# A change to a kernel

A Trainium2 kernel in raw Bass. Each change is traced through the code before it is run; then its result is given, and at the end why.

## The inputs

From the reference program:

~~~python
kernel_name = 'mk_seq_postln_d1_jaxref_r4_906d6c'
~~~

The reference program's inputs, by name, type and shape:

~~~text
L0_attn_x: float32 [8, 512, 256]
L0_attn_W_in: float32 [256, 768]
L0_attn_b_in: float32 [768]
L0_attn_short_w: float32 [768, 3]
L0_attn_short_b: float32 [768]
L0_attn_W1: float32 [3, 64]
L0_attn_b1: float32 [64]
L0_attn_f1: float32 [64]
L0_attn_W2: float32 [64, 64]
L0_attn_b2: float32 [64]
L0_attn_f2: float32 [64]
L0_attn_W3: float32 [64, 256]
L0_attn_b3: float32 [256]
L0_attn_filter_bias: float32 [256]
L0_attn_W_out: float32 [256, 256]
L0_attn_b_out: float32 [256]
L0_ffn_gate_w: float32 [16, 256]
L0_ffn_w1: float32 [16, 128, 256]
L0_ffn_w3: float32 [16, 128, 256]
L0_ffn_w2: float32 [16, 256, 128]
L0_ffn_sw1: float32 [128, 256]
L0_ffn_sw3: float32 [128, 256]
L0_ffn_sw2: float32 [256, 128]
~~~

## The kernel

This version passes the check below. Parts that the changes do not touch are left out, as marked.

~~~python
from contextlib import ExitStack
import numpy as np
import concourse.bass as bass
from concourse import mybir
F32 = mybir.dt.float32
F32R = mybir.dt.float32r
BF16 = mybir.dt.bfloat16
I32 = mybir.dt.int32
U32 = mybir.dt.uint32
ALU = mybir.AluOpType
ACT = mybir.ActivationFunctionType
AXX = mybir.AxisListType.X
P = 128
B, L, D = 8, 512, 256
TT = L // P
# ... lines 16 to 20 left out
E, TOPK, HID = 16, 4, 128
PARTS = TOPK + 1
NTOK = B * L
ROW = D + 2
UNROLL = 8
AT_H, AT_A, AT_Y = 2, 4, 5
PAIRS = UNROLL // 2
RING = UNROLL
CUTS = (3, 5, 6, 7)
NCLASS = len(CUTS) + 2
def most_tiles(batches):
    return -(-((batches * L * TOPK + E * (P - 1)) // P) // UNROLL) * UNROLL
NTILE = most_tiles(B)
NTURN, NTURN2 = NTILE // UNROLL, most_tiles(CUTS[-1]) // UNROLL
SPLIT = 2
TURN_B = B - 3
NSUM = NTURN - SPLIT * (TURN_B - 1)
UNITS = UNROLL * TURN_B
TFULL = (CUTS[0] * L * TOPK - E * (P - 1)) // P // UNROLL
GTILE = [(B - 2) * L * TOPK // P // UNROLL * UNROLL]
GTILE.append(NTILE - GTILE[0])
SPARE = NTILE - B * L * TOPK // P
# ... lines 43 to 49 left out
GROUPS = (range(8), range(8, TT * TOPK))
END_GROUPS = (GROUPS, tuple(range(n, n + TOPK) for n in range(0, TT * TOPK, TOPK)))
NPAD = (E + SPARE) * P
# ... lines 53 to 56 left out
def shape_constants():
# ... lines 58 to 73 left out
    dest = (P * np.arange(TT)[None, :, None] + p[:, None, None]) * PARTS + np.arange(TOPK)[None, None, :]
    pad = np.zeros((NPAD, ROW), np.float32)
    pad[:, ROW - 1] = NTOK * PARTS + np.arange(NPAD)
# ... lines 77 to 80 left out
    return {
# ... lines 82 to 89 left out
        "c_dest": dest.reshape(P, TT * TOPK).astype(np.float32),
# ... lines 91 to 93 left out
def after(eng, sem, value):
    if not isinstance(value, int) or value > 0:
        eng.wait_ge(sem, value)
# ... lines 97 to 100 left out
def build(nc, io, out):
    ctx = ExitStack()
    with ctx:
        def sb(name, shape, dt=F32):
            return ctx.enter_context(nc.sbuf_tensor(name, shape, dt))
        def sem(name):
            return ctx.enter_context(nc.semaphore(name))
        rows_d = nc.dram_tensor("expert_rows", [NROWS, ROW], F32, kind="Internal").ap()
        parts_d = nc.dram_tensor("token_parts", [NTOK * PARTS + NPAD, D], F32, kind="Internal").ap()
# ... lines 110 to 124 left out
        dest = sb("dest", [P, TT * TOPK])
# ... lines 126 to 142 left out
        row = sb("row", [P, TT, TOPK, ROW])
# ... lines 144 to 151 left out
        onehot = sb("onehot", [P, TT, TOPK, E])
# ... lines 153 to 156 left out
        slot = [sb(f"slot{q}", [P, TT * TOPK], U32) for q in range(2)]
        aT = sb("aT", [P, L])
        acc = sb("acc", [P, TT, D])
# ... lines 160 to 174 left out
        past = temp[:, 2 * SEG:4 * SEG].rearrange("p (a n) -> p a n", a=2)
        move = temp[:, 4 * SEG:5 * SEG]
        cnt_i = temp[:, 5 * SEG:6 * SEG].rearrange("p (k e) -> p k e", e=E).bitcast(I32)
        tab_f = temp[:, 6 * SEG:6 * SEG + 2]
        tab_col = [sb(f"tab_col{g}", [P, 2], I32) for g in range(2)]
        tab_row = sb("tab_row", [1, NTILE], I32)
        tab_e = sb("tab_e", [1, 2 * AT_Y + NTILE + 2 * UNROLL], I32)
        pad_row = sb("pad_row", [1, E], I32)
        with ExitStack() as half:
            def ab_(name, shape, dt=F32):
                return half.enter_context(nc.sbuf_tensor(name, shape, dt))
            def as_read(name, shape):
                with nc.sbuf_tensor(name, shape, F32) as place:
                    return place
            w_in_hi = ab_("w_in_hi", [P, DC, 3 * D], F32R)
            w_in = as_read("w_in", [P, DC, 3 * D])
            w_in_lo = ab_("w_in_lo", [P, DC, 3 * D], F32R)
            xT_hi = ab_("xT_hi", [P, DC, L], F32R)
            xT = as_read("xT", [P, DC, L])
            xT_lo = ab_("xT_lo", [P, DC, L], F32R)
            ups = ab_("ups", [P, UC, L + 2])
            up = [ups[:, n, :] for n in range(UC)]
            spec = ab_("spec", [P, NF, 2, 2 * D])
            even = ab_("even", [P, NF, 2 * D])
            V = ab_("V", [P, 2, 2 * D])
            x1c = ab_("x1c", [P, DC, L])
            vc = ab_("vc", [P, DC, L])
            zt = ab_("zt", [P, TT, D])
            prod = ab_("prod", [P, 2, 2, 2 * D])
            prodA, prodB = prod[:, 0, :, :], prod[:, 1, :, :]
            x0 = [ab_(f"x0_{q}", [P, DC, L]) for q in range(2)]
            Y = ab_("Y", [P, 2, 2, 2 * D])
            mats = ab_("mats", [P, TT + 2, L])
            fwd, inv = mats[:, 0:TT, :], mats[:, TT:, :]
            yx = ab_("yx", [P, DC, L])
            taps = ab_("taps", [P, DC, L])
        w13_lo = sb("w13_lo", [P, W13], F32R)
        w2_lo = sb("w2_lo", [P, W2], F32R)
        xt = sb("xt", [P, RING, ROW])
        goes = sb("goes", [P, 2 * UNROLL], I32)
        tail = sb("tail", [P, 2 * UNROLL, ROW - D])
        ty = sb("ty", [P, UNROLL, D])
        ta = sb("ta", [P, 2, 2, HID])
        tsl = sb("tsl", [P, 2, 2, HID])
        xtT_hi = sb("xtT_hi", [P, PAIRS, 2, DC, P], F32R)
        xtT_lo = sb("xtT_lo", [P, PAIRS, 2, DC, P], F32R)
        taT_hi = sb("taT_hi", [P, 2, 2, P], F32R)
        taT_lo = sb("taT_lo", [P, 2, 2, P], F32R)
        row_last = sb("row_last", [P, TT, TOPK, ROW])
        later = row_last[:, :, :, :].rearrange("p t k r -> p (t k r)")
# ... lines 225 to 230 stand in the diff
        ld_net, ld_net2, ld_decay, ld_ident, ld_win, ld_chan, ld_fwd, ld_inv, ld_out, ld_ffn, ld_moe, ld_route, ld_dump = (
            sem(n) for n in ("ld_net", "ld_net2", "ld_decay", "ld_ident", "ld_win", "ld_chan", "ld_fwd", "ld_inv", "ld_out",
                             "ld_ffn", "ld_moe", "ld_route", "ld_dump"))
        ld_xT, ld_xhi, pool_xlo = sem("ld_xT"), sem("ld_xhi"), sem("pool_xlo")
        first_hi, first_lo = sem("first_hi"), sem("first_lo")
        ld_xtok = sem("ld_xtok")
        ln_bn, ln_mv, ln_sd, ln_rstd, ln_nmr, sum_var = (
            sem(n) for n in ("ln_bn", "ln_mv", "ln_sd", "ln_rstd", "ln_nmr", "sum_var"))
        ld_bias = sem("ld_bias")
        k_mm, k_arg, k_sin, k_filt, k_fwd, k_even, k_sum, zeroed = (
            sem(n) for n in ("k_mm", "k_arg", "k_sin", "k_filt", "k_fwd", "k_even", "k_sum", "zeroed"))
        pe_u, pe_fwd, pe_y, pe_x1T, pe_gate, pe_h, pe_zT, pe_o, pe_sh, pe_rank = (
            sem(n) for n in ("pe_u", "pe_fwd", "pe_y", "pe_x1T", "pe_gate", "pe_h", "pe_zT", "pe_o",
                             "pe_sh", "pe_rank"))
        act_u, act_s, act_even, act_x1T, act_exp, act_silu, act_zT, act_x1, act_row = (
            sem(n) for n in ("act_u", "act_s", "act_even", "act_x1T", "act_exp", "act_silu", "act_zT", "act_x1", "act_row"))
        dve_V, dve_mul, dve_prod, dve_Y, dve_conv, dve_z, dve_y, dve_lg, dve_aT, dve_top, dve_r, dve_acc, dve_slot, dve_row = (
            sem(n) for n in ("dve_V", "dve_mul", "dve_prod", "dve_Y", "dve_conv", "dve_z", "dve_y", "dve_lg", "dve_aT", "dve_top",
                             "dve_r", "dve_acc", "dve_slot", "dve_row"))
        x0_sum, pool_seen, dve_seen = (sem(n) for n in ("x0_sum", "pool_seen", "dve_seen"))
        act_tap = sem("act_tap")
        tri_made = sem("tri_made")
        scattered = [sem(f"scattered{half}") for half in range(2)]
        stored = [sem(f"stored{q}") for q in range(2)]
        cut_made, tabled, pad_made, padded, tab_made, tab_ready = (
            sem(n) for n in ("cut_made", "tabled", "pad_made", "padded", "tab_made", "tab_ready"))
        ld_xt = [sem(f"ld_xt{q}") for q in range(RING)]
        t_xT, t_h, t_aT, t_y = (sem(n) for n in ("t_xT", "t_h", "t_aT", "t_y"))
        t_xhi, t_xlo, t_sl, t_a, t_ahi, t_alo, t_yc, t_goes, t_tail = (
            sem(n) for n in ("t_xhi", "t_xlo", "t_sl", "t_a", "t_ahi", "t_alo", "t_yc", "t_goes", "t_tail"))
        ld_w13 = [sem(f"ld_w13_{n}") for n in range(NPART)]
        ld_w2, lo_made = sem("ld_w2"), sem("lo_made")
        res_out = [sem(f"res_out{u}") for u in range(UNROLL)]
        ld_last = [sem(f"ld_last{t}") for t in range(TT)]
        f_add, f_root, f_ob, end_stored = (sem(n) for n in ("f_add", "f_root", "f_ob", "end_stored"))
# ... lines 266 to 271 stand in the diff
        ZEROED = 10 + UC
        HALF_ROWS = 16 * TT * TOPK // 2
        ORDER = [4, 5, 2, 3, 0, 1]
        VC = 2 * DC
        CONV_DONE = (3, 4, 7, 8)
        SUMS = ((2, 3), (7, 6))
        SPREAD = E // UNROLL
        LAST_B = TURN_B + 1
        END_B = B - 1
        ACC_STORED = (B // 2, B // 2 - 1)
        END_HALF = TT // 2
        FREE = (NTURN - 2) * PAIRS
        block = ctx.enter_context(nc.Block())
        def batches(eng, body, first=3, end=B - 1):
            for i in range(first):
                body(i, i % 2, i // 2)
            with eng.Fori((first + 1) // 2, (end + 1) // 2) as h:
                body(2 * h - 1, 1, h - 1)
                body(2 * h, 0, h)
            for i in range(end, B + 1):
# ... lines 292 to 303 stand in the diff
            return 12 * b + 3 * t
        def is0(i):
            return isinstance(i, int) and i == 0
        def is1(i):
            return isinstance(i, int) and i == 1
        def has_next(i):
            return not (isinstance(i, int) and i >= B - 1)
        def two_next(i):
            return not (isinstance(i, int) and i >= B - 2)
        def is_end(i):
            return isinstance(i, int) and i == B - 1
        def has_this(i):
            return not (isinstance(i, int) and i == B)
        def x1_bank(i, c):
            if is_end(i):
                return c
            return 4 + c if has_this(i) else 6 + c
        def zT_bank(i):
            return 4 if is0(i) else 6
        def row_of(i):
            return row_last if isinstance(i, int) and i == B - 1 else row
        def tiles(eng, turn, first, between=None, last=None, end=None):
            def group(g, q, h, sums=False):
                for j in range(PAIRS):
                    turn(g, j, q, h)
                    if sums:
                        step, steps = (g - NSUM) * PAIRS + j, (NTURN - NSUM) * PAIRS
                        for n in range(UNITS * step // steps, UNITS * (step + 1) // steps):
                            b = n // UNROLL
                            last(b, b % 2, b // 2, n % UNROLL)
            for g in range(first):
                group(g, g % 2, g // 2)
                if between:
                    between(g)
            for g in range(first, NSUM):
                group(g, g % 2, g // 2)
            for g in range(NSUM, NTURN):
                group(g, g % 2, g // 2, True)
            for j in range(AT_Y):
                g = NTURN + j // PAIRS
                turn(g, j % PAIRS, g % 2, g // 2)
            for b in (TURN_B, LAST_B):
                for u in range(UNROLL):
                    last(b, b % 2, b // 2, u)
            end()
        def back(g, j, q, h, d):
            n = (d - j + PAIRS - 1) // PAIRS
            if n > 0:
                g, j, q, h = g - n, j - d + n * PAIRS, (q - n) % 2, h + (q - n) // 2 if (q - n) // 2 else h
            else:
                j = j - d
            if isinstance(g, int) and not 0 <= g < NTURN:
                return None
            return g, j, q, h, g * PAIRS + j
        @block.sync
        def _(sp):
            bias = io["b_out"].partition_broadcast(P).unsqueeze(1).broadcast_to([P, TT, D])
            for dst, name in ((pe, "c_pe"), (fw1, "W1"), (fpar[:, :], "fpar")):
                sp.dma_start(dst, io[name]).then_inc(ld_net, 16)
# ... lines 363 to 378 left out
            for dst, name in ((eidx, "c_eidx"), (base0, "c_base"), (dest, "c_dest"), (tile_at, "c_tile")):
                sp.dma_start(dst[:, :], io[name]).then_inc(ld_route, 16)
# ... lines 381 to 383 left out
            def load_w13(n):
                k = E // NPART
                sp.dma_start(w13_lo[:, n * PART:(n + 1) * PART].bitcast(F32).rearrange("p (e c n) -> p e c n", e=k, c=DC),
# ... lines 387 to 394 left out
            def body(i, q, h):
                if two_next(i):
                    load_xT(i + 2)
                if isinstance(i, int) and i == 2:
                    sp.dma_start(rows_d[E * REGION:, :], io["c_pad"][E * P:, :]).then_inc(ld_dump, 16)
                if isinstance(i, int) and i == LAST_B + 1:
# ... lines 401 to 406 left out
                                 io["w2"].rearrange("e h d -> h e d")).then_inc(ld_w2, 16)
                    table_row(0)
                if has_next(i):
                    sp.wait_ge(dve_r, 2 * (i + 1))
                    sp.dma_start(xtok[:, :, :], bias).then_inc(ld_bias, 16)
                if isinstance(i, int) and i == LAST_B:
                    sp.wait_ge(pe_u, UC * B)
                    for n in range(NPART // 2):
                        load_w13(n)
            load_xT(1)
            batches(sp, body, 3, B - 3)
            sp.wait_ge(ld_dump, 16)
            for half in range(2):
                sp.wait_ge(scattered[half], HALF_ROWS * CUTS[0])
            sp.wait_ge(tab_ready, 32)
            sp.wait_ge(dve_r, 2 * B)
            first_row, pad_at, calls = [], [], []
            def turn(g, j, q, h):
                if not back(g, j, q, h, 0):
                    return
                if j == 0:
                    calls.append(g)
                    first_row[:] = load_several(sp, tab_row[0:1, bass.ds(g * UNROLL, UNROLL)], UNROLL,
                                                f"row{len(calls)}", NROWS - P)
                after(sp, t_tail, g * PAIRS + j + 1 - PAIRS)
                for u in (2 * j, 2 * j + 1):
                    sp.dma_start(xt[:, u, :], rows_d[bass.ds(first_row[u], P), :]).then_inc(ld_xt[u], 16)
            def pads():
                sp.wait_ge(pad_made, 1)
                for half in range(SPREAD):
                    at = load_several(sp, pad_row[0:1, half * UNROLL:(half + 1) * UNROLL], UNROLL, f"pad{half}", NROWS - P)
                    for u in range(UNROLL):
                        pad(half * UNROLL + u, at[u])
            def between(g):
                if g == 1:
                    pads()
                if g == 2:
                    table_row(1)
                if g == TFULL - 1:
                    sp.wait_ge(tab_ready, 64)
                    for half in range(2):
                        sp.wait_ge(scattered[half], HALF_ROWS * B)
                    sp.wait_ge(padded, 16 * E)
            def last(b, q, h, u):
                if u == 1:
                    if b == 0:
                        for n in range(2):
                            sp.wait_ge(stored[n], 16 * ACC_STORED[n])
                    if b in (0,) + CUTS:
                        for n in range(UNROLL):
                            sp.wait_ge(res_out[n], 16 * (most_tiles(min(c for c in CUTS if c > b)) // UNROLL))
# ... lines 458 to 466 stand in the diff
                    sp.wait_ge(res_out[n], 16 * NTURN)
                for t in range(TT):
                    at = (END_B * L + t * P) * PARTS
                    sp.dma_start(yb_end[t].rearrange("p (k d) -> p k d", k=TOPK),
                                 parts_d[at:at + P * PARTS, :].rearrange("(p k) d -> p k d", k=PARTS)[:, 0:TOPK, :]
                                 ).then_inc(end_ld[t], 16)
                sp.wait_ge(f_ob, 1)
                sp.wait_ge(act_x1, TT * 2 * B - 1)
                sp.dma_start(out[END_B, L // 2:, :].rearrange("(t p) d -> p t d", p=P), ob[END_B % 2][:, END_HALF:, :]
                             ).then_inc(end_stored, 16)
            tiles(sp, turn, TFULL, between, last, end)
            sp.wait_ge(stored[0], 16 * (ACC_STORED[0] + B // 2))
            sp.wait_ge(stored[1], 16 * (ACC_STORED[1] + B // 2))
            sp.wait_ge(end_stored, 16)
        @block.gpsimd
        def _(pool):
            def round_x(i):
                after(pool, pe_u, UC * i)
                pool.dma_start(xT_hi[:, :, :], io["xT"][i].rearrange("(c p) t -> p c t", p=P)).then_inc(ld_xhi, 16)
            def rest_x(i):
                pool.wait_ge(ld_xT, 16 * (i + 1))
                pool.wait_ge(ld_xhi, 16 * i)
                nc.gpsimd.tensor_tensor(out=xT_lo[:, :, :], in0=xT[:, :, :], in1=xT_hi[:, :, :].bitcast(F32),
                                        op=ALU.subtract).then_inc(pool_xlo, 1)
            def add_taps(i, q):
                pool.wait_ge(act_tap, 2 * DC * (i + 1))
                pool.dma_start(x0[q][:, :, :], taps[:, :, :], accum_op=ALU.add).then_inc(x0_sum, 16)
            def add_newest(i, q):
                pool.wait_ge(x0_sum, 16 * (2 * i + 1))
                pool.dma_start(x0[q][:, :, :], ups[:, VC:, 2:], accum_op=ALU.add).then_inc(x0_sum, 16)
            def add_x(i):
                pool.wait_ge(ld_bias, 16 * (i + 1))
                pool.dma_start(xtok[:, :, :], io["x"][bass.ds(i, 1)].rearrange("o (t p) d -> p (o t) d", p=P),
                               accum_op=ALU.add).then_inc(ld_xtok, 16)
            round_x(1)
            add_x(0)
            pool.wait_ge(dve_z, DC)
            add_taps(0, 0)
            rest_x(1)
            add_newest(0, 0)
            def body(i, q, h):
                if is0(i):
                    pool.dma_start(w13_hi[:, :].rearrange("p (e c n) -> p e c n", e=E, c=DC),
                                   io["w13"].rearrange("e (c p) n -> p e c n", p=P)).then_inc(ld_moe, 16)
                    pool.dma_start(w2_hi[:, :].rearrange("p (e d) -> p e d", e=E),
                                   io["w2"].rearrange("e h d -> h e d")).then_inc(ld_moe, 16)
                third = not (is0(i) or is1(i))
                if is1(i):
                    add_x(i)
                if two_next(i):
# ... lines 517 to 534 left out
                if not is0(i):
# ... lines 536 to 541 left out
                    if has_next(i):
                        scatters(i - 1, 1 - q, group[:TOPK])
                        add_newest(i + 1, 1 - q)
                        add_x(i + 1)
                        group = group[TOPK:]
                    scatters(i - 1, 1 - q, group)
            def groups_of(b):
                return END_GROUPS[b - B + 2] if isinstance(b, int) and b >= B - 2 else GROUPS
            def scatters(b, q, group):
                for n in group:
                    if isinstance(b, int) and b >= B - 2 and n % TOPK == 0:
                        pool.wait_ge(act_row, TT * b + n // TOPK + 1)
                    scatter(n, q, row_of(b))
            def scatter(n, q, src):
                pool.indirect_dma_start(
                    out=rows_d, out_offset=bass.IndirectOffsetOnAxis(ap=slot[q][:, n:n + 1], axis=0),
                    in_=src[:, n // TOPK, n % TOPK, :], in_offset=None).then_inc(scattered[n // (TT * TOPK // 2)], 16)
# ... lines 559 to 563 left out
            def behind(k, pairs):
                if isinstance(k, int) and k >= FREE:
                    return 0
                return min(k + pairs + 1, NTURN * PAIRS) if isinstance(k, int) else k + pairs + 1
            def turn(g, j, q, h):
                pair = back(g, j, q, h, AT_Y)
                if pair:
# ... lines 571 to 575 left out
                    for u in (2 * v, 2 * v + 1):
# ... lines 577 to 579 left out
                        pool.indirect_dma_start(
                            out=parts_d,
# ... lines 582 to 584 left out
                    if k < TOPK:
# ... lines 586 to 595 left out
        def _(pe_e):
            te_ = nc.tensor
            def forward(f, src, done, i=0):
                for s in range(2):
# ... lines 600 to 602 left out
                    for part in range(2):
                        for t in range(2):
                            mm = te_.matmul(ps[:, part * D:(part + 1) * D],
                                            fwd[:, 2 * s + t, part * NF * P + f * P:part * NF * P + (f + 1) * P],
                                            src[:, 2 * s + t, :], start=(t == 0), stop=(t == 1))
                    mm.then_inc(done, 1)
            def project_u(i, pieces=range(UC)):
                for n in pieces:
# ... lines 611 to 621 left out
                    for c in range(DC):
                        for part, (w, x) in enumerate(((w_in_hi, xT_hi), (w_in_lo, xT_hi), (w_in_hi, xT_lo))):
                            mm = te_.matmul(bank[n % 2][:, :], w[:, c, m * P:(m + 1) * P], x[:, c, :],
                                            start=(c == 0 and part == 0), stop=(c == DC - 1 and part == 2))
                    mm.then_inc(pe_u, 1)
            def first_piece(m):
                for part, (w, x) in enumerate(((w_in_hi, xT_hi), (w_in_lo, xT_hi), (w_in_hi, xT_lo))):
                    pe_e.wait_ge(first_lo if part else first_hi, (2 + DC, DC, DC + 1)[part])
                    for c in range(DC):
                        mm = te_.matmul(bank[0][:, :], w[:, c, m * P:(m + 1) * P], x[:, c, :],
                                        start=(c + part == 0), stop=(c == DC - 1 and part == 2))
# ... lines 633 to 681 left out
            def body(i, q, h):
# ... lines 683 to 699 left out
                elif not is0(i):
# ... lines 701 to 715 left out
            def inverse(i):
                after(pe_e, dve_r, 2 * i)
                for at, r in enumerate((3, 0, 1, 2)):
                    if at < 2:
                        pe_e.wait_ge(dve_Y, YN * (i + 1) - 1 + at)
                    for c in range(DC):
                        for part in range(2):
                            kind = (part, 1, 1 - part, 0)[r]
                            mm = te_.matmul(bank[4 + c][:, r * P:(r + 1) * P],
                                            Y[:, kind, r % 2, part * D + c * P:part * D + (c + 1) * P],
                                            inv[:, part, r * P:(r + 1) * P], start=(part == 0), stop=(part == 1))
                        if at == QUAD - 1:
                            mm.then_inc(pe_y, 1)
            def transpose_x1(i, q):
# ... lines 730 to 732 left out
                elif has_this(i):
# ... lines 734 to 794 left out
            def turn(g, j, q, h):
# ... lines 796 to 799 left out
                if pair:
                    _, v, _, _, k = pair
                    if isinstance(k, int) and k == 0:
                        pe_e.wait_ge(dve_slot, SLOT_N * B)
                    pe_e.wait_ge(t_a, k + 1)
                    for a in range(2):
                        mm = te_.transpose(bank[4 + v % 2][:, a * P:(a + 1) * P], ta[:, v % 2, a, :], ident[:, :])
                    mm.then_inc(t_aT, 1)
                pair = back(g, j, q, h, AT_H)
                if pair:
                    _, v, _, _, k = pair
                    if isinstance(k, int) and k == 0:
                        pe_e.wait_ge(act_silu, B)
                        pe_e.wait_ge(lo_made, W13 // LOW)
                    pe_e.wait_ge(t_xlo, k + 1)
                    for a in range(2):
                        e = expert[k][a]
                        for c in range(DC):
                            at = bass.ds(e * (DC * 2 * HID) + c * 2 * HID, 2 * HID)
                            mm = products((w13_hi[:, at], w13_lo[:, at]),
                                          (xtT_hi[:, v, a, c, :], xtT_lo[:, v, a, c, :]),
                                          bank[2 + v % 2][:, a * 2 * HID:(a + 1) * 2 * HID], c == 0, c == DC - 1)
                    mm.then_inc(t_h, 1)
                    if isinstance(k, int) and k == 0:
                        shared_out(B, 6)
                pair = back(g, j, q, h, 0)
                if pair:
                    after(pe_e, t_xlo, pair[4] - 1)
                    for a in range(2):
                        at = 2 * j + a
                        pe_e.wait_ge(ld_xt[at], 16 * (g + 1))
                        for c in range(DC):
                            mm = te_.transpose(bank[j % 2][:, (a * DC + c) * P:(a * DC + c + 1) * P], xt[:, at, c * P:(c + 1) * P],
                                               ident[:, :])
                    mm.then_inc(t_xT, 1)
                pair = back(g, j, q, h, AT_Y)
                if pair:
                    _, v, _, _, k = pair
                    if isinstance(k, int) and k == 0:
                        pe_e.wait_ge(dve_acc, 2 * B)
                        pe_e.wait_ge(lo_made, (W13 + W2) // LOW)
                    pe_e.wait_ge(t_alo, k + 1)
                    experts = expert.pop(k)
                    for a in range(2):
                        at = bass.ds(experts[a] * D, D)
                        mm = products((w2_hi[:, at], w2_lo[:, at]), (taT_hi[:, v % 2, a, :], taT_lo[:, v % 2, a, :]),
                                      bank[6 + v % 2][:, a * D:(a + 1) * D], True, True)
                    mm.then_inc(t_y, 1)
            def second_table(g):
                if g == 3:
                    pe_e.wait_ge(tab_ready, 64)
# ... lines 851 to 863 stand in the diff
            def last(b, q, h, u):
                if in_tail(b) and u % 2 == 0 and on_pe(b, u // 2):
                    sum_one(b, u // 2)
            def end():
                sum_one(END_B, 1)
                sum_one(END_B, 3)
            tiles(pe_e, turn, 4, second_table, last, end)
        @block.scalar
        def _(act):
            sc = nc.scalar
            sc.dma_start(w_in[:, :, :], io["W_in"].rearrange("(c p) n -> p c n", p=P)).then_inc(ld_win, 16)
            sc.dma_start(chan[:, :], io["chan"]).then_inc(ld_chan, 16)
            act.wait_ge(zeroed, ZEROED)
            sc.activation(sd[:, :], mhalf[:, :], ACT.Sin).then_inc(first_hi, 1)
            act.wait_ge(ld_win, 16)
            for c in range(DC):
                sc.copy(w_in_hi[:, c, :], w_in[:, c, :]).then_inc(first_hi, 1)
            act.wait_ge(ld_xT, 16)
            sc.copy(xT_hi[:, :, :], xT[:, :, :]).then_inc(first_hi, 1)
            act.wait_ge(ld_chan, 16)
            def net_sin(n):
                act.wait_ge(k_arg, ARG_N * (n + 1))
                sc.activation((h1T, h2T[0:HF, :])[n], arg, ACT.Sin).then_inc(k_sin, 1)
            def copy_x1T(i):
                for c in range(DC):
                    act.wait_ge(pe_x1T, 2 * (i - 1) + c + 1)
                    sc.copy(x1T[:, c, :], bank[x1_bank(i, c)][:, :]).then_inc(act_x1T, 1)
            def short_conv(i, q, between=None):
                def first_tap(n):
                    m = ORDER[n]
                    act.wait_ge(act_u, UC * i + n + 1)
                    if n < 2:
                        after(act, pe_zT, 2 * i)
                    elif n < 4:
                        after(act, dve_z, DC * i)
                    else:
                        after(act, dve_y, DC * (i - 1))
                    dst = (x0[q], x1c, vc)[m // DC][:, m % DC, :]
                    sc.activation(dst, up[n][:, 0:L], ACT.Identity, bias=s_b[:, m:m + 1],
                                  scale=tap(0, m)).then_inc(act_s, 1)
                for n, m in enumerate(ORDER):
                    act.wait_ge(pe_u, UC * i + n + 1)
                    if n < VC:
                        after(act, dve_conv, 2 * VC * (i - 1) + CONV_DONE[n])
                    else:
                        after(act, x0_sum, 32 * i)
                    sc.activation(up[n][:, 2:], bank[n % 2][:, :], ACT.Identity, bias=b_in[:, m:m + 1]
                                  ).then_inc(act_u, 1)
                    if n:
                        first_tap(n - 1)
# ... lines 914 to 926 left out
            def store_acc(i, q):
                act.wait_ge(dve_acc, 2 * (i + 1))
                sc.dma_start(parts_d[bass.ds(i * L * PARTS, L * PARTS), :].rearrange("(t p k) d -> p t k d", p=P, k=PARTS)[:, :, TOPK, :],
                             acc[:, :, :]).then_inc(stored[q], 16)
# ... lines 931 to 935 left out
            def copy_even(n, f, src, done):
                act.wait_ge(src, 2 * (NF * n + f) + 1)
# ... lines 938 to 944 left out
            def body(i, q, h):
# ... lines 946 to 960 left out
                elif not is0(i):
# ... lines 962 to 990 left out
            def fill_rows(i, q, ts=range(TT)):
                for t in ts:
                    if row_of(i) is row:
                        after(act, scattered[t // 2], HALF_ROWS * i)
                    sc.copy(row_of(i)[:, t, :, 0:D], x1[q][:, t:t + 1, :].broadcast_to([P, TOPK, D])).then_inc(act_row, 1)
            batches(act, body)
            def turn(g, j, q, h):
# ... lines 998 to 1003 left out
                if pair:
                    _, v, _, _, k = pair
                    act.wait_ge(t_h, k + 1)
# ... lines 1007 to 1009 left out
                if pair:
# ... lines 1011 to 1014 left out
                    after(act, t_goes, pair[4] - 2 * PAIRS + 1)
                    after(act, t_yc, 2 * (pair[4] - 2 * PAIRS + 1))
# ... lines 1017 to 1028 left out
            def copy_sum(b, q, t):
                act.wait_ge(pe_sum, pe_sums(b, t))
                sc.copy(s1[q][:, t, :], bank[4 + t // 2][:, 0:D]).then_inc(act_sum, 1)
            def finish(b, q, h, half):
# ... lines 1033 to 1035 left out
                for t in range(half * END_HALF, (half + 1) * END_HALF):
                    sc.activation(ob[q][:, t, :], s1[q][:, t, :], ACT.Identity, bias=nmr[:, t:t + 1],
# ... lines 1038 to 1059 left out
            def end():
                q, t = END_B % 2, TT - 1
                drain_root(LAST_B)
                for half in range(2):
                    finish(LAST_B, 1 - q, LAST_B // 2, half)
                store(LAST_B, 1 - q)
# ... lines 1066 to 1070 left out
                for n in range(END_HALF):
                    sc.activation(ob[q][:, n, :], s1[q][:, n, :], ACT.Identity, bias=nmr[:, n:n + 1],
# ... lines 1073 to 1078 left out
                sc.activation(ob[q][:, t, :], s1[q][:, t, :], ACT.Identity, bias=nmr[:, t:t + 1],
# ... lines 1080 to 1082 left out
        def _(dve):
# ... lines 1084 to 1096 left out
            def net_arg(n):
# ... lines 1098 to 1105 left out
                for s, part in enumerate((PI2_HI, PI2_MID, PI2_LO)):
                    dve.wait_ge(k_arg, ARG_N * n + 3 + s)
                    ve.scalar_tensor_tensor(arg, turns, -part, arg, ALU.mult, ALU.add).then_inc(k_arg, 1)
                dve.wait_ge(k_arg, ARG_N * n + 6)
                ve.tensor_scalar(arg, arg, PI_MAX, -PI_MAX, ALU.min, ALU.max).then_inc(k_arg, 1)
            def conv(i, n):
                for tap_at in (1, 2):
                    for p in (n, n + 1):
                        m = ORDER[p]
                        dst = (None, x1c, vc)[m // DC][:, m % DC, :]
# ... lines 1116 to 1119 left out
                        ve.scalar_tensor_tensor(dst, up[p][:, tap_at:L + tap_at], tap(tap_at, m), dst,
# ... lines 1121 to 1125 left out
            def fold(n, f, src, copied, dst, done):
                dve.wait_ge(src, 2 * (NF * n + f + 1))
                dve.wait_ge(copied, NF * n + f + 1)
                odd = bank[SUMS[f][1]][:, :]
                ve.tensor_tensor(dst[:, 0, 0:2 * D], even[:, f, :], odd, ALU.add).then_inc(done, 1)
                ve.tensor_tensor(dst[:, 1, 0:2 * D], even[:, f, :], odd, ALU.subtract).then_inc(done, 1)
            def norm_stats(src, t):
                ve.bn_stats(stats[:, t, :], src[:, t, :]).then_inc(ln_bn, 1)
# ... lines 1134 to 1266 left out
            def low13(n):
# ... lines 1268 to 1270 left out
                ve.tensor_tensor(w13_lo[:, at], w13_lo[:, at].bitcast(F32), w13_hi[:, at].bitcast(F32),
# ... lines 1272 to 1285 left out
            def top(i):
# ... lines 1287 to 1292 left out
                ve.tensor_reduce(out=den[:, :], in_=m8[:, :, 0:TOPK], axis=AXX, op=ALU.add).then_inc(dve_top, 1)
# ... lines 1294 to 1297 left out
                ve.tensor_tensor(onehot[:, :, :, :],
                                 eidx[:, :].unsqueeze(1).unsqueeze(1).broadcast_to([P, TT, TOPK, E]),
                                 i8[:, :, 0:TOPK].unsqueeze(3).broadcast_to([P, TT, TOPK, E]),
# ... lines 1301 to 1308 left out
            def add_shared(i, q, h, at=0):
                after(dve, stored[q], 16 * h)
                for a in range(2):
                    dve.wait_ge(pe_sh, 2 * (i - 1) + a + 1)
                    ve.tensor_tensor(acc[:, 2 * a:2 * a + 2, :], bank[at + a][:, :].rearrange("p (t d) -> p t d", d=D),
                                     x1[1 - q][:, 2 * a:2 * a + 2, :], ALU.add).then_inc(dve_acc, 1)
            def slots(i, q, h, at):
# ... lines 1316 to 1322 left out
                ve.tensor_tensor(onehot[:, :, :, :], onehot[:, :, :, :],
                                 slot_e[:, :, :].unsqueeze(2).broadcast_to([P, TT, TOPK, E]), ALU.mult).then_inc(dve_slot, 1)
# ... lines 1325 to 1343 left out
            def end_rows(i, half):
# ... lines 1345 to 1347 left out
                ve.tensor_tensor(row_of(i)[:, at, :, D], m8[:, at, 0:TOPK],
                                 rden[:, at].unsqueeze(2).broadcast_to([P, TT // 2, TOPK]), ALU.mult).then_inc(dve_row, 1)
                to = dest[:, half * TT // 2 * TOPK:(half + 1) * TT // 2 * TOPK]
                after(dve, dve_row, ROW_N * i)
                ve.tensor_copy(row_of(i)[:, at, :, D + 1], to.rearrange("p (t k) -> p t k", k=TOPK)).then_inc(dve_row, 1)
                ve.tensor_scalar(to, to, float(L * PARTS), None, ALU.add).then_inc(dve_row, 1)
            def table(g, parts=range(4)):
                for part in parts:
                    steps = [TAB_AT[g][part]]
# ... lines 1357 to 1360 left out
                    if part == 0:
# ... lines 1362 to 1367 left out
                        step(ve.tensor_copy(cnt_i, cnt))
                    if part == 1:
                        step(ve.tensor_scalar(cnt_i, cnt_i, P.bit_length() - 1, None, ALU.arith_shift_right))
                        step(ve.tensor_copy(edge[:, 1:, :], cnt_i))
                        step(ve.tensor_tensor(cnt, edge[:, 1:, :], edge[:, 0:NCLASS, :], ALU.subtract))
                        step(ve.tensor_tensor_scan(cend, ones[:, 0:SEG], cnt.rearrange("p k e -> p (k e)"), 0.0, ALU.mult, ALU.add))
                    if part == 2:
                        step(ve.tensor_tensor(cnt, edge[:, 1:, :], cend.rearrange("p (k e) -> p k e", e=E), ALU.subtract))
                        step(ve.scalar_tensor_tensor(cnt, cnt, float(P), base0[:, :].unsqueeze(1).broadcast_to([P, NCLASS, E]),
                                                     ALU.mult, ALU.add))
                        val, mv = cnt.rearrange("p k e -> p (k e)"), move
                        step(ve.tensor_tensor(mv[:, 0:SEG - 1], val[:, 1:SEG], val[:, 0:SEG - 1], ALU.subtract))
                        step(ve.tensor_scalar(mv[:, SEG - 1:SEG], edge[:, NCLASS, E - 1:E], float(-P), float(REGION), ALU.mult, ALU.add))
                    if part == 3:
                        step(ve.tensor_scalar(past[:, 0, :], cend, tile_at[:, g:g + 1], None, ALU.is_le))
                        step(ve.tensor_tensor(past[:, 1, :], past[:, 0, :], tile_at[:, 4:4 + SEG], ALU.mult))
                        step(ve.tensor_tensor(past[:, 0, :], past[:, 0, :], move, ALU.mult))
                        step(ve.tensor_reduce(out=tab_f, in_=past, axis=AXX, op=ALU.add))
                        step(ve.tensor_scalar(tab_col[g][:, 0:1], tab_f[:, 0:1], tile_at[:, 2 + g:3 + g], None, ALU.add))
                        step(ve.tensor_copy(tab_col[g][:, 1:2], tab_f[:, 1:2]))
                        ve.sem_inc(tab_made, 1)
            for i in range(B + 1):
                body(i, i % 2, i // 2)
            def turn(g, j, q, h):
                if isinstance(g, int) and g == 1:
                    table(1, (j,))
                pair = back(g, j, q, h, AT_A)
                if pair:
                    _, v, _, _, k = pair
                    dve.wait_ge(t_ahi, k + 1)
                    ve.tensor_tensor(taT_lo[:, v % 2, :, :].rearrange("p a t -> p (a t)"), bank[4 + v % 2][:, 0:2 * P],
                                     taT_hi[:, v % 2, :, :].rearrange("p a t -> p (a t)").bitcast(F32), ALU.subtract
                                     ).then_inc(t_alo, 1)
                pair = back(g, j, q, h, AT_H)
                if pair:
                    _, v, _, _, k = pair
                    dve.wait_ge(t_sl, k + 1)
                    ve.tensor_tensor(ta[:, v % 2, :, :], bank[2 + v % 2][:, :].rearrange("p (a n) -> p a n", a=2)[:, :, HID:],
                                     tsl[:, v % 2, :, :], ALU.mult).then_inc(t_a, 1)
                pair = back(g, j, q, h, 0)
                if pair:
                    _, v, _, _, k = pair
                    dve.wait_ge(t_xhi, k + 1)
                    ve.tensor_tensor(xtT_lo[:, v, :, :, :].rearrange("p a c t -> p (a c t)"), bank[v % 2][:, :],
                                     xtT_hi[:, v, :, :, :].rearrange("p a c t -> p (a c t)").bitcast(F32), ALU.subtract
                                     ).then_inc(t_xlo, 1)
                    if isinstance(k, int) and k == 1:
                        gated(B)
                    if isinstance(k, int) and k == 3:
                        add_shared(B, B % 2, B // 2, 6)
                    if isinstance(k, int) and 1 <= k <= W2 // LOW:
# ... lines 1419 to 1429 stand in the diff
                    ve.tensor_tensor(src[:, 0:2 * D], src[:, 0:2 * D], src[:, 2 * D:4 * D], ALU.add).then_inc(f_add, 1)
                    dve.wait_ge(f_add, n + 1)
                    ve.tensor_tensor(dst, src[:, 0:D], src[:, D:2 * D], ALU.add).then_inc(f_add, 1)
                if part == 1:
                    dve.wait_ge(f_add, n + 2)
                    ve.tensor_tensor(dst, dst, fifth, ALU.add).then_inc(f_add, 1)
                    dve.wait_ge(f_add, n + 3)
                    norm_stats(s1[q], t)
            def pe_stats(b, q, t):
                dve.wait_ge(act_sum, pe_sums(b, t))
                norm_stats(s1[q], t)
            def norm_end(b):
                if b < TURN_B - 1:
                    dve.wait_ge(f_root, b + 1)
                else:
                    dve.wait_ge(drain_sd, b - TURN_B + 2)
                    ve.reciprocal(rstd[:, :], sd[:, :]).then_inc(drain_rstd, 1)
                    dve.wait_ge(drain_rstd, b - TURN_B + 2)
                ve.scalar_tensor_tensor(nmr[:, :], mean, -1.0, rstd[:, :], ALU.mult, ALU.mult).then_inc(ln_nmr, 1)
            def half_var(half):
                dve.wait_ge(ln_bn, TT * (B + END_B) + TT - 1 + half)
                for t in range(half * END_HALF, (half + 1) * END_HALF):
                    ve.bn_aggr(out=mv[:, t, :], in_=stats[:, t, :]).then_inc(end_mv, 1)
            def half_end(half):
                at = slice(half * END_HALF, (half + 1) * END_HALF)
                dve.wait_ge(end_root, half + 1)
                ve.reciprocal(rstd[:, at], sd[:, at]).then_inc(end_rstd, 1)
                dve.wait_ge(end_rstd, half + 1)
                ve.scalar_tensor_tensor(nmr[:, at], mv[:, at, 0], -1.0, rstd[:, at], ALU.mult, ALU.mult).then_inc(end_nmr, 1)
            def last(b, q, h, u):
                if b and u == 0:
                    norm_var(B + b - 1)
                    if b < TURN_B:
                        dve.wait_ge(ln_mv, TT * (B + b))
                        ve.tensor_scalar(var[:, :], mv[:, :, 1], EPS, None, ALU.add).then_inc(sum_var, 1)
                if b and u == 4:
                    norm_end(b - 1)
                if not on_pe(b, u // 2):
                    sum_parts(b, q, u // 2, u % 2)
                elif u % 2:
                    pe_stats(b, q, u // 2)
            def end():
                q, t = END_B % 2, END_HALF
                norm_var(B + LAST_B)
                norm_end(LAST_B)
                for part in range(2):
                    sum_parts(END_B, q, 0, part)
                for part in range(2):
                    sum_parts(END_B, q, 2, part)
                pe_stats(END_B, q, 1)
                half_var(0)
# ... lines 1481 to 1486 left out
                ve.tensor_scalar(ob[q][:, t, :], s1[q][:, t, :], rstd[:, t:t + 1], nmr[:, t:t + 1], ALU.mult, ALU.add).then_inc(f_ob, 1)
# ... lines 1488 to 1522 left out
~~~

## The check

Each version is built for the chip and then run in the instruction-level simulator with its race detector on. The run must end, and the outputs must be finite and agree with the reference within bounds. A version can fail by a data race, a semaphore race, a deadlock, NaN or inf, wrong values, a read of memory that it has not written, or a refusal by the build. The simulator fills memory that was never written with NaN and refuses most reads of bytes that still belong to an earlier tile.

## Change 1, to the kernel above

~~~diff
--- before.py
+++ after.py
@@ -225,6 +225,7 @@
         ob = [later[:, 0:TT * D].rearrange("p (t d) -> p t d", d=D), xtok[:, :, :]]
         more_parts = later[:, TT * D:(TT + PARTS) * D]
         yb = [early[:, t * PARTS * D:(t + 1) * PARTS * D] for t in range(TT - 1)] + [more_parts]
+        yb_late = [w13_lo[:, t * PARTS * D:(t + 1) * PARTS * D].bitcast(F32) for t in range(TT)]
         s1 = [r, x1[0]]
         yb_end = [w13_hi[:, t * TOPK * D:(t + 1) * TOPK * D].bitcast(F32) for t in range(TT)]
         bank = [ctx.enter_context(nc.psum_tensor(f"bank{q}", [P, 512], F32)) for q in range(8)]
@@ -266,6 +267,7 @@
         end_mv, end_root, end_rstd, end_nmr = (sem(n) for n in ("end_mv", "end_root", "end_rstd", "end_nmr"))
         drain_sd, drain_rstd = sem("drain_sd"), sem("drain_rstd")
         end_ld = [sem(f"end_ld{t}") for t in range(TT)]
+        late_ld = [sem(f"late_ld{t}") for t in range(TT)]
         pe_sum, act_sum = sem("pe_sum"), sem("act_sum")
         ARG_N, TOP_N, SLOT_N, YN, ROW_N = 7, 2 * TT + 4, 4, 6, 6
         TAB_AT = ((0, 3, 7, 11), (17, 21, 25, 29))
@@ -292,12 +294,20 @@
                 body(i, i % 2, i // 2)
         def in_tail(b):
             return isinstance(b, int) and b >= TURN_B
+        def is_late(b):
+            return isinstance(b, int) and b == LAST_B
         def is_last(b):
             return isinstance(b, int) and b == END_B
         def on_pe(b, t):
             return in_tail(b) and t % 2 == 1
         def pe_sums(b, t):
             return 2 * (b - TURN_B) + (t + 1) // 2
+        def parts_of(b, t):
+            if is_last(b):
+                return yb_end[t], acc[:, t, :]
+            if is_late(b):
+                return yb_late[t], yb_late[t][:, TOPK * D:PARTS * D]
+            return yb[t], yb[t][:, TOPK * D:PARTS * D]
         def dve_adds(b, t):
             if in_tail(b):
                 return 12 * TURN_B + 6 * (b - TURN_B) + 3 * (t // 2)
@@ -458,9 +468,16 @@
                 if u % 2:
                     load_part(b, u // 2)
             def load_part(b, t):
-                if b:
+                if is_late(b):
+                    sp.wait_ge(t_h, NTURN * PAIRS)
+                elif b:
                     sp.wait_ge(ln_bn, TT * (B + b - 1) + t + 1)
                 at = (b * L + t * P) * PARTS
+                if is_late(b):
+                    sp.dma_start(yb_late[t][:, 0:PARTS * D].rearrange("p (k d) -> p k d", k=PARTS),
+                                 parts_d[at:at + P * PARTS, :].rearrange("(p k) d -> p k d", k=PARTS)[:, 0:PARTS, :]
+                                 ).then_inc(late_ld[t], 16)
+                    return
                 sp.dma_start(yb[t], parts_d[at:at + P * PARTS, :].rearrange("(p k) d -> p (k d)", k=PARTS)).then_inc(ld_last[t], 16)
             def end():
                 for n in range(UNROLL):
@@ -851,13 +868,14 @@
             def sum_one(b, t):
                 if is_last(b):
                     pe_e.wait_ge(end_ld[t], 16)
+                elif is_late(b):
+                    pe_e.wait_ge(late_ld[t], 16)
                 else:
                     pe_e.wait_ge(ld_last[t], 16 * (b + 1))
                 if b > TURN_B:
                     pe_e.wait_ge(act_sum, pe_sums(b - 1, t))
-                part = [yb[t][:, k * D:(k + 1) * D] for k in range(PARTS)]
-                if is_last(b):
-                    part = [yb_end[t][:, k * D:(k + 1) * D] for k in range(TOPK)] + [acc[:, t, :]]
+                src, fifth = parts_of(b, t)
+                part = [src[:, k * D:(k + 1) * D] for k in range(TOPK)] + [fifth]
                 for k in range(PARTS):
                     mm = te_.matmul(bank[4 + t // 2][:, 0:D], ident[:, :], part[k], start=(k == 0), stop=(k == PARTS - 1))
                 mm.then_inc(pe_sum, 1)
@@ -1419,11 +1437,13 @@
                         low2(k - 1)
             def sum_parts(b, q, t, part):
                 n = dve_adds(b, t)
-                dst, src = s1[q][:, t, :], yb_end[t] if is_last(b) else yb[t]
-                fifth = acc[:, t, :] if is_last(b) else src[:, TOPK * D:PARTS * D]
+                dst = s1[q][:, t, :]
+                src, fifth = parts_of(b, t)
                 if part == 0:
                     if is_last(b):
                         dve.wait_ge(end_ld[t], 16)
+                    elif is_late(b):
+                        dve.wait_ge(late_ld[t], 16)
                     else:
                         dve.wait_ge(ld_last[t], 16 * (b + 1))
                     dve.wait_ge(act_x1, TT * (B + b - 1))
~~~

### Trace

1. The hunks in order.
   - Hunk 1 adds `yb_late`, four F32 views of `w13_lo`, each PARTS*D columns wide.
   - Hunk 2 adds four semaphores, `late_ld[t]`.
   - Hunk 3 adds `is_late` and `parts_of`.
   - Hunk 4 makes `load_part` for LAST_B wait on `t_h` instead of `ln_bn`, load into `yb_late[t]` and increment `late_ld[t]`.
   - Hunk 5 makes PE `sum_one` wait on `late_ld` and take operands from `parts_of`.
   - Hunk 6 does the same in DVE `sum_parts`.

2. Numbers. B=8, so TURN_B=5, LAST_B=6, END_B=7. TT=4, TOPK=4, PARTS=5, D=256. `most_tiles(8)`: (16384+2032)//128 = 143, rounded up to 144. NTURN=18, PAIRS=4, NTURN*PAIRS=72.

3. Does `yb_late` fit in `w13_lo`? Its last column is 4*5*256 = 5120. PE indexes `w13_lo` by `e * (DC * 2 * HID) + c * 2 * HID`, which with DC=2 spans 16*512 = 8192 columns. The view fits and adds no SBUF. The name `w13_lo` is made before this line, and the F32 bitcast of an F32R slice is the form that `load_w13` uses for its DMA destination, so DMA source and destination are both F32 and no cast is asked of the SP queue.

4. Four more semaphores: the printed lists come to about 140, even with several NPART entries. The Trainium skill's overview gives 256 per NeuronCore. There is room.

5. Who still reads `w13_lo` when the late load writes it? The only printed PE reader is the AT_H product, `products((w13_hi[:, at], w13_lo[:, at]), ...)`, closed by `mm.then_inc(t_h, 1)`.
   - The count goes up once per pair. In the tail g=18, j=0 and d=2: `back` gives n=1, so g=17, j=2, k=70. At j=1 it gives k=71. At j=2, n=0 and g=18 is out of range, so None.
   - So `t_h` ends at exactly 72, and the 72nd increment sits on the last product of the last pair. The TensorE page says matmuls complete in program order, so `sp.wait_ge(t_h, NTURN * PAIRS)` covers every read. The value is met only by all 72 increments.

6. Earlier writers of those bytes through `w13_lo` are the `load_w13` DMAs and DVE `low13`. PE at k=0 does `pe_e.wait_ge(lo_made, W13 // LOW)` before its first product, and `low13` subtracts in place from the loaded bytes. The chain DMA, DVE, PE, `t_h`, SP orders them all. The DVE wait on `ld_w13` stands in left-out lines, but the subtraction needs it in either version.

7. Could SP wait for ever? In `tiles`, `last(6, ...)` comes after every `turn`, so SP has issued all `xt` loads and both `table_row` calls by then. It has also issued batch 5's loads, which PE and DVE need for `last(5, ...)`. PE's 72nd `t_h` lies in its tail turns, before PE's `last(5, ...)`, and needs nothing that SP issues at batch 6. No cycle.

8. Trips of `load_part(6, t)`: u=1,3,5,7 gives t=0,1,2,3, one load per `late_ld[t]`, total 16. Readers wait for 16: PE for t=1 and 3 (`on_pe`), DVE for t=0 and 2. One DMA per semaphore, so no partial counts from two transfers mix.
   - `ld_last[t]` now stops at 96. The printed waits on it ask 16*(b+1) with b at most 5, so 96 suffices. Those left out cannot be judged.

9. Is the DRAM data there? At b=6, u=1, `if b in (0,) + CUTS` still runs before the load and waits on `res_out` for `most_tiles(7)`, since 6 is in CUTS. The fifth part comes from `store_acc` of batch 6: ACC_STORED = (4, 3), waited at b=0, and even batches 0, 2, 4, 6 make four on `stored[0]`. Both waits precede the load on SP.
   - The source view `"(p k) d -> p k d"` with 0:PARTS covers 128 x 5 x 256, as the destination does. Row p*5+k goes to partition p, columns k*D onward, the same layout as `yb`.

10. What did the removed `ln_bn` wait protect? Value TT*(B+5)+t+1 meant that batch 5's stats for tile t were done, which freed `yb[t]`. The late load does not write `yb[t]`. It also ordered PE's and DVE's batch 6 work after batch 5's stats indirectly, so the users of `s1` need a check.
    - DVE writing `s1[0][:, t, :]` for batch 6 overwrites batch 4. `dve.wait_ge(act_x1, TT * (B + b - 1))` remains, with value 52, the completions through batch 4. Closed.
    - ACT `copy_sum(6, 1)` writes `s1[0]` tile 1, which DVE's batch 4 stats read. DVE runs those stats before `norm_end(4)`, whose `nmr` ACT's finish of batch 4 needs. The place of that finish in ACT's `last` is left out; the printed `end`, which finishes LAST_B one batch late, fits finish(4) standing in ACT's `last(5)`, ahead of `copy_sum(6, ...)`.
    - `stats[:, t, :]` for batch 6 follows `norm_var(B + 5)` on DVE at u=0, as before.

11. PSUM. `sum_one(6, 1)` writes bank 4 and `sum_one(6, 3)` bank 5. The wait `act_sum >= pe_sums(5, t)`, that is 1 and 2, is kept, so ACT has read batch 5's value from that bank. The other uses of banks 4 and 5 end before batch 5's sums, and those lines are unchanged. The group still opens with start at k=0.

12. Operands. For b=6 `src` is F32 [P, 1280] and `fifth` its columns 1024:1280, so `part` has five slices. PE gets F32 `ident` with F32 data, as with `yb_end`. DVE's in-place add touches columns 0:512 from 512:1024, fifth untouched, with full equal partitions. For b=7 `parts_of` returns `yb_end[t], acc[:, t, :]`, and otherwise `yb[t]` with its own tail, the same as the removed lines. When `sum_parts` is called with part 1, `src` goes unused apart from `fifth`.

13. Does `yb_late` overlap anything live? `early`, `later`, `r` and `x1[0]` are in use while PE still reads `w13_lo` (sums run from turn NSUM on), so they must lie elsewhere. `yb_end` is in `w13_hi`. Nothing printed after the tail reads `w13_lo` as weights.

14. Weighing. No fault was found. The riskiest access is the late DMA into `w13_lo`, closed by `sp.wait_ge(t_h, NTURN * PAIRS)`. Remaining doubt lies in the left-out ACT order and in any hidden reliance on the removed `ln_bn` wait. The forecast is that the version passes.

Verdict before the run: it passes the check (chance of passing: 88 in 100).

### Result

The version passed the check. It also gave the right result on a Trainium2 chip.

## Why change 1 passed

A near version failed with a semaphore race:

~~~text
SemaphoreRace: DVE (I-12906) waits for semaphore $217 ld_last0 >= 96, which can be met by SP (I-1087) (incremented it to 96) and also by SP (I-1103) (incremented it to 112): on hardware the wait may pass after either.
~~~

From that version to this one:

~~~diff
--- before.py
+++ after.py
@@ -268,4 +268,5 @@
         drain_sd, drain_rstd = sem("drain_sd"), sem("drain_rstd")
         end_ld = [sem(f"end_ld{t}") for t in range(TT)]
+        late_ld = [sem(f"late_ld{t}") for t in range(TT)]
         pe_sum, act_sum = sem("pe_sum"), sem("act_sum")
         ARG_N, TOP_N, SLOT_N, YN, ROW_N = 7, 2 * TT + 4, 4, 6, 6
@@ -294,4 +295,6 @@
         def in_tail(b):
             return isinstance(b, int) and b >= TURN_B
+        def is_late(b):
+            return isinstance(b, int) and b == LAST_B
         def is_last(b):
             return isinstance(b, int) and b == END_B
@@ -303,5 +306,5 @@
             if is_last(b):
                 return yb_end[t], acc[:, t, :]
-            if isinstance(b, int) and b == LAST_B:
+            if is_late(b):
                 return yb_late[t], yb_late[t][:, TOPK * D:PARTS * D]
             return yb[t], yb[t][:, TOPK * D:PARTS * D]
@@ -466,14 +469,13 @@
                     load_part(b, u // 2)
             def load_part(b, t):
-                late = isinstance(b, int) and b == LAST_B
-                if late:
+                if is_late(b):
                     sp.wait_ge(t_h, NTURN * PAIRS)
                 elif b:
                     sp.wait_ge(ln_bn, TT * (B + b - 1) + t + 1)
                 at = (b * L + t * P) * PARTS
-                if late:
+                if is_late(b):
                     sp.dma_start(yb_late[t][:, 0:PARTS * D].rearrange("p (k d) -> p k d", k=PARTS),
                                  parts_d[at:at + P * PARTS, :].rearrange("(p k) d -> p k d", k=PARTS)[:, 0:PARTS, :]
-                                 ).then_inc(ld_last[t], 16)
+                                 ).then_inc(late_ld[t], 16)
                     return
                 sp.dma_start(yb[t], parts_d[at:at + P * PARTS, :].rearrange("(p k) d -> p (k d)", k=PARTS)).then_inc(ld_last[t], 16)
@@ -867,4 +869,6 @@
                 if is_last(b):
                     pe_e.wait_ge(end_ld[t], 16)
+                elif is_late(b):
+                    pe_e.wait_ge(late_ld[t], 16)
                 else:
                     pe_e.wait_ge(ld_last[t], 16 * (b + 1))
@@ -1439,4 +1443,6 @@
                     if is_last(b):
                         dve.wait_ge(end_ld[t], 16)
+                    elif is_late(b):
+                        dve.wait_ge(late_ld[t], 16)
                     else:
                         dve.wait_ge(ld_last[t], 16 * (b + 1))
~~~

Batch 6's load no longer waits for `ln_bn`. It waits for `sp.wait_ge(t_h, NTURN * PAIRS)`, so nothing makes it follow batch 5's reads. The easiest break was the completion count.

In the near version the late load still did `.then_inc(ld_last[t], 16)`. Batch 5's wait is `16 * (b + 1)` = 96, and batch 6's increment makes 112. The message names that pair: DVE's `ld_last0 >= 96` could be met by either SP DMA. Before the change, `sp.wait_ge(ln_bn, TT * (B + b - 1) + t + 1)` held batch 6's load until batch 5's stats for that tile were done, hence after that wait.

Here `late_ld[t]` takes the late load, and PE and DVE wait on it for 16 from one DMA each. So `ld_last[t]` ends at 96, and every printed wait on it has one meeting increment. The rule comes from the message. The DMA page warns of the same hazard: two DMAs in flight on one semaphore can fill each other's count.

The new bytes are safe too: `t_h` reaches 72 only on the last printed product that reads `w13_lo`.

The trace in hindsight. The forecast was right. Step 8 decided it: one load per `late_ld[t]`, with `ld_last[t]` ending at 96. It did not say why 112 would be a fault. Step 10 asked what the removed `ln_bn` wait protected and missed that it kept batch 5's wait for 96 ahead of batch 6's increment.

Step 5's 72 (k=70 and 71 in the tail) and step 3's 5120 of 8192 recount correctly.

Step 6's `ld_w13` wait, step 10's place of ACT's finish and step 13's "must lie elsewhere" rested on left-out lines or a guess. The pass shows that none of them hid a fault in the simulator, and the chip run gave the right result.

To carry over. When a load moves to a new buffer and drops the wait that held it behind the previous readers, check whether its completion semaphore is still shared: an earlier, unmet wait on that semaphore can then be met by the new load, unless the new load's increment is ordered after the increments which that wait counts.
